# A change to a kernel

A Trainium2 kernel in raw Bass. Each change is traced through the code before it is run; then its result is given, and at the end why.

## The inputs

From the reference program:

~~~python
kernel_name = 'mk_xattn_ffn_d1_seqx_r4_0ca18f'
~~~

The reference program's inputs, by name, type and shape:

~~~text
x: float32 [16, 128, 1024]
ctx_4096: float32 [16, 128, 1024]
L0_xattn_Wq: float32 [512, 128]
L0_xattn_Wk: float32 [512, 128]
L0_xattn_Wv: float32 [512, 128]
L0_xattn_Wo: float32 [128, 512]
L0_xattn_bo: float32 [128]
L0_xattn_g: float32 [1, 128, 1]
L0_ffn_Wq: float32 [64, 1024]
L0_ffn_Wr: float32 [48, 64]
L0_ffn_aux_keys: float32 [256, 64]
L0_ffn_aux_values: float32 [256, 1024]
L0_ffn_Wvd: float32 [64, 1024]
L0_ffn_Wvu: float32 [1024, 64]
L0_ffn_Wu1: float32 [256, 1024]
L0_ffn_bu1: float32 [256]
L0_ffn_Wu2: float32 [1, 256]
L0_ffn_bu2: float32 [1]
L0_ffn_gate_w1: float32 []
L0_ffn_gate_bias: float32 []
L0_ffn_log_rel: float32 [256]
~~~

## The kernel

This version passes the check below. Parts that the changes do not touch are left out, as marked.

~~~python
import concourse.bass as bass
from concourse import mybir
from contextlib import ExitStack
F32 = mybir.dt.float32
F32R = mybir.dt.float32r
ALU = mybir.AluOpType
ACT = mybir.ActivationFunctionType
AX = mybir.AxisListType.X
P = 128
B = 16
C = 128
N = 1024
H, DH = 8, 64
HD = H * DH
T = HD // P
J = N // P
HALF = N // 2
PAIR = 2 * H
EARLY = 8
YB = 4
BY_VECTOR = 2
BLK = 32
QUAD = P // BLK
MOVED = 16 * QUAD * QUAD
LN_EPS = 1e-5
NORM_FLOOR = 1e-24
BOT, RDIM, NSLOT, TOPK, VB = 64, 48, 256, 8, 64
UH = N // 4
UQ = UH + BOT
NEG = -3.0e38
TAU_LOW, TAU_HIGH, EARLY_EXIT = 0.5, 2.0, 0.05
def wait(engine, sem, value):
    if value > 0:
        engine.wait_ge(sem, value)
def place(h):
    return (h % 2) * (H // 2) + h // 2
def attention_ffn_kernel(nc, x, ctx_rows, ctx_cols, WqT_raw, WkT_raw, Wv_rows, WoT_rows, bo_row, g_col, Wuq_cols,
# ... lines 38 to 40 left out
    with ctx:
        def sb(name, shape, dt=F32, scope=ctx):
            return scope.enter_context(nc.sbuf_tensor(name, shape, dt))
        def sem(name):
            return ctx.enter_context(nc.semaphore(name))
        X = sb("x_all", [P, B, N])
# ... lines 47 to 52 left out
        VV = sb("VV", [P, NSLOT // P, P])
# ... lines 54 to 92 left out
        U = sb("U", [P, H, C], scope=att)
# ... lines 94 to 129 left out
        top8 = sb("top8", [P, 2, TOPK], scope=ffn)
        replaced = sb("replaced", [P, NSLOT], scope=ffn)
        outside = sb("outside", [P, NSLOT], scope=ffn)
        logits = sb("logits", [P, 2, NSLOT], scope=ffn)
        nlmax = sb("nlmax", [P, 2], scope=ffn)
        w_sb = sb("w_sb", [P, 2, NSLOT], scope=ffn)
        wsum = sb("wsum", [P, B, 1], scope=ffn)
        wrec = sb("wrec", [P, B, 1], scope=ffn)
        oscale = sb("oscale", [P, B, 1], scope=ffn)
# ... lines 139 to 142 left out
        gate = sb("gate", [P, B, 1], scope=ffn)
        ffn.close()
        y_out = q_hd
        def ps(name, shape):
            return ctx.enter_context(nc.psum_tensor(name, shape, F32))
# ... lines 148 to 153 left out
        def k_psum(b, i):
            return q_slot if b == 0 and i % 2 else k_slot
        def unit_psum(b):
            return gm if b < EARLY else turn[:, b % 2 * HALF:(b % 2 + 1) * HALF]
        def early_step(b, i):
            return 4 * (b - B - 1) + i
        small = [gm[:, :], ob[:, :]]
        w_psum = turn[:, 0:NSLOT]
        z_psum = turn[:, HALF:HALF + C]
        def score_psum(b):
            return k_slot[:, b * HALF:(b + 1) * HALF] if b < 2 else small[b % 2]
        def query_psum(b):
            return q_slot[:, b % 2 * HALF:b % 2 * HALF + P] if b >= B - 2 else small[b % 2][:, 0:P]
        def queries(b):
            if b == B:
                return range(B - 2, B)
            return range(2 * (b - EARLY - 1), 2 * (b - EARLY))
        logtotal_psum = gm[:, HALF - 1:HALF]
        k_weights_in = sem("k_weights_in")
        q_weights_in = sem("q_weights_in")
        head_weights_in = sem("head_weights_in")
        ident_in = sem("ident_in")
        side_in = sem("side_in")
        table_in = sem("table_in")
        log_rel_in = sem("log_rel_in")
        x_in = [sem(f"x_in{k}") for k in range(2)]
        ctx_loaded = sem("ctx_loaded")
# ... lines 181 to 184 left out
        out_stored = [sem(f"out_stored{k}") for k in range(YB)]
# ... lines 186 to 268 left out
        gate_done = sem("gate_done")
        scores = sem("scores")
        top_step = sem("top_step")
        masked = sem("masked")
        outside_done = sem("outside_done")
        logits_ready = sem("logits_ready")
# ... lines 275 to 283 left out
        f_scaled = sem("f_scaled")
        wrec_done = sem("wrec_done")
        oscale_done = sem("oscale_done")
        y_ready = sem("y_ready")
        y_last = sem("y_last")
        block = ctx.enter_context(nc.Block())
        PERIODS = B + 3
        TABLES, FFN_DMAS = 5, 5
        def has(b):
            return 0 <= b < B
        @block.sync
        def _(sp):
            def load_ctx(b):
                wait(sp, ctx_hi_done, b)
                wait(sp, ctx_lo_done, b)
                sp.dma_start(ctx_in[:, :], ctx_rows[b]).then_inc(ctx_loaded, 16)
            def load_ctxT(b):
                wait(sp, g_prod, 2 * (b - 1))
                sp.dma_start(ctxT[:, b % 2, :, :], ctx_cols[b]).then_inc(ctxT_in[b % 2], 16)
            def load_x(b):
                sp.dma_start(X[:, b, :], x[b]).then_inc(x_in[b % 2], 16)
            def move_k(b, half):
                sp.wait_ge(k_T, 4 * b + 2 * half + 2)
                wait(sp, g_prod, 2 * (b - 1) + half + 1)
                for q in range(QUAD):
                    for a in range(QUAD):
                        sp.dma_start(ekT[q * BLK:(q + 1) * BLK, 2 * half:2 * half + 2, a, :],
                                     kt[a * BLK:(a + 1) * BLK, 2 * half:2 * half + 2,
                                        q * J * BLK:(q + 1) * J * BLK]).then_inc(k_moved[half], 16)
            sp.dma_start(WkT_in, WkT_raw).then_inc(k_weights_in, 16)
            load_ctx(0)
            load_x(0)
            sp.dma_start(WqT_in, WqT_raw).then_inc(q_weights_in, 16)
            sp.dma_start(Wv_in, Wv_rows).then_inc(head_weights_in, 16)
            sp.dma_start(WoT_in, WoT_rows).then_inc(head_weights_in, 16)
            load_ctxT(0)
            load_ctx(1)
            load_x(1)
            sp.dma_start(ident[:, :], identity).then_inc(ident_in, 16)
            sp.dma_start(bo_bc[:, :], bo_row.broadcast_to([P, C])).then_inc(side_in, 16)
            sp.dma_start(g_in[:, :], g_col).then_inc(side_in, 16)
            load_ctxT(1)
            for b in range(B):
# ... lines 327 to 334 left out
            for half in range(2):
                sp.wait_ge(k_moved[half], MOVED * B)
            sp.dma_start(Wuq_in[:, :, :], Wuq_cols).then_inc(wuq_in, 16)
            sp.dma_start(bu1[:, :], bu1_row.broadcast_to([P, UH])).then_inc(ffn_in, 16)
            sp.wait_ge(q_prod, 4 * B)
            sp.wait_ge(g_prod, 2 * B)
            sp.wait_ge(m_prod, B)
            for src, dst in ((Wu2_row.broadcast_to([P, UH]), Wu2[:, :]),
                             (bu2_row.broadcast_to([P, 1]), bu2[:, :]),
                             (gate_w_row.broadcast_to([P, 1]), gate_w[:, :]),
                             (gate_b_row.broadcast_to([P, 1]), gate_b[:, :])):
                sp.dma_start(dst, src).then_inc(ffn_in, 16)
            sp.dma_start(WvuT_in[:, :], WvuT_raw).then_inc(wvu_in, 16)
            for b in range(B - BY_VECTOR):
                sp.wait_ge(y_ready, b + 1)
                sp.dma_start(out[b], y_out[:, b % YB, :]).then_inc(out_stored[b % YB], 16)
            for n, b in enumerate(range(B - BY_VECTOR, B)):
                for half in range(2):
                    cols = slice(half * HALF, (half + 1) * HALF)
                    sp.wait_ge(y_last, 2 * n + half + 1)
                    sp.dma_start(out[b][:, cols], y_out[:, b % YB, cols]).then_inc(out_stored[b % YB], 16)
            for k in range(YB):
                sp.wait_ge(out_stored[k], 16 * (B // YB + (k >= YB - BY_VECTOR)))
        @block.tensor
        def _(pe):
            def product(dst, lhs, rhs):
                nc.tensor.matmul(dst, lhs[0], rhs[0], start=True, stop=False)
                nc.tensor.matmul(dst, lhs[1], rhs[0], start=False, stop=False)
                return nc.tensor.matmul(dst, lhs[0], rhs[1], start=False, stop=True)
            def k_tile(b, i):
                pe.wait_ge(ctx_lo_done, b + 1)
                wait(pe, k_exp, 4 * b + i - (b == 0))
                for n in range(2):
                    cols = slice(n * HALF, (n + 1) * HALF)
                    last = product(k_psum(b, i)[:, cols], [w[:, i * P:(i + 1) * P] for w in WkT],
                                   [ctx_hi[:, b % 2, cols], ctx_lo[:, b % 2, cols]])
                last.then_inc(k_prod, 1)
            def q_pair(b, i):
                pe.wait_ge(x_split, b + 1)
                wait(pe, q_sub, 4 * b + i)
                for n in range(2):
                    rows = slice((2 * i + n) * P, (2 * i + n + 1) * P)
                    last = product(q_slot[:, n * HALF:(n + 1) * HALF],
                                   [xn_hi[:, b % 2, rows], xn_lo[:, b % 2, rows]], [w[:, :] for w in WqT])
                last.then_inc(q_prod, 1)
            def q_turn(b, i):
                pe.wait_ge(q_mul, 4 * b + i + 1)
                for t in range(T):
                    for n in range(2):
                        last = nc.tensor.transpose(turn[:, (2 * t + n) * P:(2 * t + n + 1) * P],
                                                   qs_sb[:, i % 2, n * HALF + t * P:n * HALF + (t + 1) * P],
                                                   ident[:, :])
                last.then_inc(q_T, 1)
            def g_part(b, half, js):
                if js[0] == 0:
                    pe.wait_ge(k_moved[half], MOVED * (b + 1))
                    if half == 0:
                        pe.wait_ge(ctxT_in[b % 2], 16 * (b // 2 + 1))
                        wait(pe, mt_copied, b)
                cols = slice(half * 2 * P, (half + 1) * 2 * P)
                for j in js:
                    last = nc.tensor.matmul(gm[:, cols], ctxT[:, b % 2, j, :], ekT[:, 2 * half:2 * half + 2, :, j * BLK:(j + 1) * BLK],
                                            start=(j == 0), stop=(j == J - 1))
                if js[-1] == J - 1:
                    last.then_inc(g_prod, 1)
            def m_product(b):
                pe.wait_ge(g_copied, b + 1)
                for h in range(H):
                    r = DH * (h % 2)
                    last = nc.tensor.matmul(gm[r:r + DH, (h // 2) * C:(h // 2 + 1) * C],
                                            g_sb[:, h * DH:(h + 1) * DH], U[:, place(h), :], start=True, stop=True)
                last.then_inc(m_prod, 1)
# ... lines 407 to 420 left out
            def o_turn(b):
                pe.wait_ge(o_scaled, b + 1)
                for j in range(J):
                    last = nc.tensor.transpose(turn[:, j * P:(j + 1) * P], o_sb[:, b % 2, j, :], ident[:, :])
                last.then_inc(o_T, 1)
            def head_products():
                pe.wait_ge(head_weights_in, 16 * 2)
                for h in range(H):
                    r = DH * (h % 2)
                    last = nc.tensor.matmul(turn[:, place(h) * C:(place(h) + 1) * C], Wv_in[r:r + DH, h // 2, :],
                                            WoT_in[r:r + DH, h // 2, :], start=True, stop=True)
                last.then_inc(u_prod, 1)
            def value_products():
                pe.wait_ge(table_in, 16 * TABLES)
                for s in range(NSLOT // P):
                    for j in range(J):
                        last = nc.tensor.matmul(ob[:, s * VB:(s + 1) * VB], valuesT[:, j, s * P:(s + 1) * P],
                                                WvdT[:, j, :], start=(j == 0), stop=(j == J - 1))
                last.then_inc(vv_prod, 1)
                nc.tensor.matmul(ob[0:RDIM, NSLOT:2 * NSLOT], WrT, keysT, start=True, stop=True).then_inc(rk_prod, 1)
            def score_product():
                pe.wait_ge(vv_copied, 1)
                pe.wait_ge(rk_copied, 1)
                nc.tensor.matmul(ob[0:BOT, 0:NSLOT], Wr_in, rkT, start=True, stop=True).then_inc(b1_prod, 1)
            def h_transpose(b, k):
                pe.wait_ge(h_done, b + 1)
                wait(pe, hT_hi_done, b - 1)
                wait(pe, hT_lo_done, b - 1)
                for j in range(J):
                    last = nc.tensor.transpose(slot[k][:, j * P:(j + 1) * P], hbuf[:, k, j * P:(j + 1) * P],
                                               ident[:, :])
                last.then_inc(h_T, 1)
# ... lines 453 to 461 left out
                        last = nc.tensor.matmul(dst[:, 0:UQ], hT[a][:, k, j, :], WuqT[c][:, j, :],
                                                start=(j == 0 and n == 0), stop=(j == J - 1 and n == 2))
                last.then_inc(units_prod, 1)
            def query_transpose(b, k):
                pe.wait_ge(rows_copied, max(b, EARLY - 1) + 1)
                wait(pe, query_done, b - 1)
                nc.tensor.transpose(query_psum(b), q_rows[:, b, :], ident[:, :]).then_inc(rows_T, 1)
            def score(b):
                pe.wait_ge(query_done, b + 1)
                wait(pe, logits_ready, b - 1)
                nc.tensor.matmul(score_psum(b), query[:, b, :], scoreB[:, :], start=True, stop=True).then_inc(scores, 1)
            def hidden_step(b):
                if b == EARLY + 5:
                    pe.wait_ge(logsum_done, 1)
                    pe.wait_ge(query_done, 2 * (b - EARLY - 1))
                    nc.tensor.matmul(logtotal_psum, ones[:, :], logsum[:, :], start=True, stop=True).then_inc(logtotal, 1)
                if b + 1 < B:
                    if b == 0:
                        pe.wait_ge(q_sub, 4 * B)
                    h_transpose(b + 1, (b + 1) % 2)
                if b < B:
                    if b == 0:
                        pe.wait_ge(mt_copied, B)
                        pe.wait_ge(wuq_hi, 1)
                        pe.wait_ge(wuq_lo, 1)
                    if b == EARLY:
                        pe.wait_ge(x1_done, B)
                    if b < B - 1:
                        hidden_products(b, b % 2)
                if b > EARLY:
                    if b == EARLY + 1:
                        pe.wait_ge(units_biased, EARLY)
                        pe.wait_ge(o_copied, 2 * B)
                        pe.wait_ge(query_ones, 1)
                    if b == EARLY + 5:
                        pe.wait_ge(normv_step, 1)
                    for n in queries(b):
                        query_transpose(n, n % 2)
                if b == B - 2:
                    pe.wait_ge(log_rel_in, 16 * 2)
                    for n in range(2):
                        score(n)
                if b == B - 1:
                    hidden_products(b, b % 2)
                    pe.wait_ge(query_done, B - 2)
                    for n in range(2, 4):
                        score(n)
            copies = {q_turn: (q_copied, 4), o_turn: (x1_done, 1)}
            used = []
            def take_turn(user, b, i=0):
                if used:
                    before, n = used.pop()
                    pe.wait_ge(copies[before][0], n)
                used.append((user, copies[user][1] * b + i + 1))
# ... lines 516 to 563 left out
            def w_transpose(b, k):
                pe.wait_ge(w_done, b + 1)
                wait(pe, wT_copied, b)
                for s in range(NSLOT // P):
                    last = nc.tensor.transpose(w_psum[:, s * C:(s + 1) * C], w_sb[:, k, s * P:(s + 1) * P],
                                               ident[:, :])
                last.then_inc(w_T, 1)
            def z_product(b, k):
                pe.wait_ge(wT_copied, b + 1)
                wait(pe, z_split, b)
                for s in range(NSLOT // P):
                    last = nc.tensor.matmul(z_psum, VV[:, s, :], wT[:, k, s, :], start=(s == 0),
                                            stop=(s == NSLOT // P - 1))
                last.then_inc(z_prod, 1)
            def f_product(b, k):
                pe.wait_ge(z_split, b + 1)
                if b == 0:
                    pe.wait_ge(logits_ready, 2)
                wait(pe, f_scaled, b - 1)
                for n in range(2):
                    cols = slice(n * HALF, (n + 1) * HALF)
                    nc.tensor.matmul(slot[k][:, cols], zT[:, k, :], WvuT_hi[:, cols], start=True, stop=False)
                    last = nc.tensor.matmul(slot[k][:, cols], zT[:, k, :], WvuT_lo[:, cols], start=False, stop=True)
                last.then_inc(f_prod, 1)
            pe.wait_ge(units_biased, B)
            pe.wait_ge(rows_copied, B)
            pe.wait_ge(query_done, B)
            pe.wait_ge(wvu_hi, 1)
# ... lines 592 to 602 left out
        def _(act):
            def ctx_high(b):
                act.wait_ge(ctx_loaded, 16 * (b + 1))
                wait(act, k_prod, 4 * (b - 1))
                nc.scalar.copy(ctx_hi[:, b % 2, :], ctx_in[:, :]).then_inc(ctx_hi_done, 1)
            def x_layernorm(b):
                act.wait_ge(x_rstd, b + 1)
                act.wait_ge(x_nb, b + 1)
                wait(act, x_split, b)
                nc.scalar.activation(xn[:, :], X[:, b, :], ACT.Identity, bias=nb[:, :],
                                     scale=rstd[:, :]).then_inc(x_norm, 1)
            def x_high(b):
                act.wait_ge(x_norm, b + 1)
                wait(act, q_prod, 4 * (b - 1))
                nc.scalar.copy(xn_hi[:, b % 2, :], xn[:, :]).then_inc(x_hi, 1)
            def k_exponential(b, i):
                act.wait_ge(k_max, 4 * b + i + 1)
                wait(act, k_T, 4 * b + i - 1)
                wait(act, krec_done, b - 1)
                nc.scalar.activation(ek[:, i % 2, :], k_psum(b, i)[:, :], ACT.Exp, bias=nkm[:, i:i + 1],
                                     accum_out=ksum[:, b % 2, i:i + 1]).then_inc(k_exp, 1)
            def g_copy(b):
                act.wait_ge(g_prod, 2 * (b + 1))
                wait(act, m_prod, b)
                nc.scalar.copy(g_sb[:, :], gm[:, :]).then_inc(g_copied, 1)
            def q_exponential(b, i):
                act.wait_ge(q_sub, 4 * b + i + 1)
                nc.scalar.activation(qs_sb[:, i % 2, :], qs_sb[:, i % 2, :], ACT.Exp).then_inc(q_exp, 1)
            def q_copy(b, i):
                act.wait_ge(q_T, 4 * b + i + 1)
                wait(act, o_prod, 4 * (b - 1) + i + 1)
                nc.scalar.copy(q_hd[:, :, 2 * i * P:2 * (i + 1) * P],
                               turn[:, :].rearrange("p (t n) -> p t n", t=T)).then_inc(q_copied, 1)
            def o_copy(b, half):
                act.wait_ge(o_prod, 4 * b + 2 * (half + 1))
                wait(act, o_T, b - 1)
                wait(act, l2_sum, 2 * b)
                nc.scalar.copy(o_sb[:, b % 2, 4 * half:4 * half + 4, :],
                               ob[:, :].rearrange("p (j c) -> p j c", c=C)).then_inc(o_copied, 1)
            def o_square(b, half):
                act.wait_ge(o_copied, 2 * b + half + 1)
                wait(act, rn_pow, b)
                wait(act, o_T, b)
                for j in range(4 * half, 4 * half + 4):
                    last = nc.scalar.activation(o_sb[:, (b + 1) % 2, j, :], o_sb[:, b % 2, j, :], ACT.Square,
                                                accum_out=l2[:, j:j + 1])
                last.then_inc(l2_sum, 1)
            def mt_scale(b):
                act.wait_ge(m_prod, b + 1)
                act.wait_ge(kscale_done, b + 1)
                wait(act, o_prod, 4 * (b - 1))
                for t in range(T):
                    last = nc.scalar.mul(mt_sb[:, b % 2, t, :], gm[:, t * C:(t + 1) * C], kscale[:, t:t + 1])
                last.then_inc(mt_copied, 1)
            def h_scale(b, k):
                act.wait_ge(nb2_done, b + 1)
                wait(act, h_T, b - 1)
                wait(act, y_done, b - 1)
                nc.scalar.activation(hbuf[:, k, :], X[:, b, :], ACT.Identity, bias=nb2[:, b, :],
                                     scale=rstd2[:, b, :]).then_inc(h_done, 1)
            def hT_high(b, k):
                act.wait_ge(h_T, b + 1)
                wait(act, units_prod, b - 1)
                nc.scalar.copy(hT[0][:, k, :, :], slot[k][:, :].rearrange("p (j c) -> p j c", j=J)).then_inc(hT_hi_done, 1)
            def unit_gelu(b, k):
                act.wait_ge(units_biased, b + 1)
                nc.scalar.activation(units[:, k, :], units[:, k, :], ACT.Gelu_apprx_tanh).then_inc(gelu_done, 1)
            def unit_sum(b, k):
                act.wait_ge(gelu_weighted, b + 1)
                nc.scalar.activation(units[:, k, :], units[:, k, :], ACT.Identity,
                                     accum_out=learned[:, b, :]).then_inc(learned_done, 1)
            def hidden_step(b):
                if b == 0:
                    act.wait_ge(q_prod, 4 * B)
                    act.wait_ge(m_prod, B)
                    hT_high(0, 0)
                if b + 1 < B:
                    hT_high(b + 1, (b + 1) % 2)
                if has(b - 1):
                    unit_gelu(b - 1, (b - 1) % 2)
                if b + 2 < B:
                    h_scale(b + 2, b % 2)
                if b == EARLY + 3:
                    act.wait_ge(varh_step, 2)
                    nc.scalar.activation(logv[:, :], varh[:, :], ACT.Ln, bias=ones[:, 0:1]).then_inc(logv_done, 1)
                if 0 < b < B:
                    unit_sum(b - 1, (b - 1) % 2)
# ... lines 690 to 697 left out
            for b in range(PERIODS):
                p, o, e = b - 1, b - 2, b - 3
                for i in range(4):
# ... lines 701 to 751 left out
                    if b == B and i == 3:
                        for half in range(2):
                            act.wait_ge(k_moved[half], MOVED * B)
                        h_scale(0, 0)
                        h_scale(1, 1)
# ... lines 757 to 760 left out
            def softmax_exp(b, k):
                act.wait_ge(logits_ready, b + 1)
                wait(act, w_T, b - 1)
                nc.scalar.activation(w_sb[:, k, :], logits[:, k, :], ACT.Exp, bias=nlmax[:, k:k + 1],
                                     accum_out=wsum[:, b, :]).then_inc(w_done, 1)
            def wT_copy(b, k):
                act.wait_ge(w_T, b + 1)
                wait(act, z_prod, b - 1)
                nc.scalar.copy(wT[:, k, :, :].rearrange("p s c -> p (s c)"), w_psum).then_inc(wT_copied, 1)
            def zT_copy(b, k):
                act.wait_ge(z_prod, b + 1)
                wait(act, f_prod, b - 1)
                nc.scalar.copy(zT[:, k, :], z_psum).then_inc(z_copied, 1)
            def f_scale(b, k):
                act.wait_ge(oscale_done, b // 2 + 1)
                act.wait_ge(f_prod, b + 1)
                wait(act, out_stored[b % YB], 16 * (b // YB))
                nc.scalar.mul(y_out[:, b % YB, :], slot[k][:, :], oscale[:, b, :]).then_inc(f_scaled, 1)
            for i in range(1, B + 2 + BY_VECTOR):
                if has(i - 1):
                    softmax_exp(i - 1, (i - 1) % 2)
                if i == 1:
                    unit_sum(B - 1, (B - 1) % 2)
                    act.wait_ge(learned_done, B)
                    act.wait_ge(half3_done, 1)
                    nc.scalar.activation(ga[:, :], learned[:, :, 0], ACT.Tanh, bias=half3[:, 0:1],
                                         scale=0.5).then_inc(gate_tanh, 1)
                if i == 2:
                    act.wait_ge(gate_arg, 1)
                    nc.scalar.activation(gb[:, :], ga[:, :], ACT.Tanh, bias=half3[:, 2:3],
                                         scale=half3[:, 1:2]).then_inc(gate_tanh, 1)
                if 0 <= i - 4 < B - BY_VECTOR:
                    f_scale(i - 4, i % 2)
                if has(i - 2):
                    zT_copy(i - 2, i % 2)
                if has(i - 1):
                    wT_copy(i - 1, (i - 1) % 2)
        @block.gpsimd
        def _(pool):
            def ctx_low(b):
                pool.wait_ge(ctx_hi_done, b + 1)
                nc.gpsimd.tensor_tensor(ctx_lo[:, b % 2, :], ctx_in[:, :], ctx_hi[:, b % 2, :].bitcast(F32),
                                        ALU.subtract).then_inc(ctx_lo_done, 1)
            def rstd_pow(b):
                pool.wait_ge(x_mv, b + 1)
                wait(pool, x_norm, b)
                wait(pool, x_nb, b)
                nc.gpsimd.tensor_scalar(ve[:, :], mv1[:, 1:2], LN_EPS, None, ALU.add).then_inc(x_ve, 1)
                pool.wait_ge(x_ve, b + 1)
                nc.gpsimd.tensor_tensor(rstd[:, :], ve[:, :], half_neg[:, 0:1], ALU.pow).then_inc(x_rstd, 1)
            def x_low(b):
                pool.wait_ge(x_hi, b + 1)
                nc.gpsimd.tensor_tensor(xn_lo[:, b % 2, :], xn[:, :], xn_hi[:, b % 2, :].bitcast(F32),
                                        ALU.subtract).then_inc(x_split, 1)
            def q_scale(b, i):
                pool.wait_ge(q_rec, 4 * b + i + 1)
                e = qs_sb[:, i % 2, :].rearrange("p (m d) -> p m d", d=DH)
                nc.gpsimd.tensor_tensor(e, e, qrec[:, i % 2, :].unsqueeze(2).broadcast_to([P, PAIR, DH]),
                                        ALU.mult).then_inc(q_mul, 1)
            def mt_bias(b):
                pool.wait_ge(mt_copied, b + 1)
                pool.wait_ge(bo_halved, 1)
                nc.gpsimd.tensor_tensor(mt_sb[:, b % 2, 0, :], mt_sb[:, b % 2, 0, :], bo_bc[:, :],
                                        ALU.add).then_inc(mt_biased, 1)
            def norm_scale(b):
                pool.wait_ge(l2_sum, 2 * (b + 1))
                nc.gpsimd.tensor_scalar(l2c[:, :], l2[:, :], NORM_FLOOR, None, ALU.max).then_inc(l2_clamped, 1)
                pool.wait_ge(l2_clamped, b + 1)
                nc.gpsimd.tensor_tensor(rn[:, :], l2c[:, :], half_neg[:, 0:J], ALU.pow).then_inc(rn_pow, 1)
                pool.wait_ge(rn_pow, b + 1)
                nc.gpsimd.tensor_tensor(o_sb[:, b % 2, :, :], o_sb[:, b % 2, :, :],
                                        rn[:, :].unsqueeze(2).broadcast_to([P, J, C]), ALU.mult).then_inc(o_scaled, 1)
            def rstd2_pow(b):
                pool.wait_ge(mv2_done, b + 1)
                nc.gpsimd.tensor_scalar(ve2[:, :], mv2[:, b, 1:2], LN_EPS, None, ALU.add).then_inc(ve2_done, 1)
                pool.wait_ge(ve2_done, b + 1)
                nc.gpsimd.tensor_tensor(rstd2[:, b, :], ve2[:, :], half_neg[:, 0:1], ALU.pow).then_inc(rstd2_done, 1)
            def hidden_sum(b):
                pool.wait_ge(h_done, b + 1)
                nc.gpsimd.tensor_tensor(X[:, b, :], X[:, b, :], hbuf[:, b % 2, :], ALU.add).then_inc(y_done, 1)
            nc.gpsimd.memset(half_neg[:, :], -0.5).then_inc(consts, 1)
            nc.gpsimd.memset(ones[:, :], 1.0).then_inc(consts, 1)
            pool.wait_ge(consts, 2)
            nc.gpsimd.memset(scoreB[BOT:P, :], 0.0).then_inc(score_zeros, 1)
            pool.wait_ge(score_zeros, 1)
            rstd_pow(0)
            x_low(0)
            ctx_low(1)
            nc.gpsimd.dma_start(valuesT, values_cols).then_inc(table_in, 16)
            nc.gpsimd.dma_start(WvdT, Wvd_cols).then_inc(table_in, 16)
            nc.gpsimd.dma_start(keysT, keysT_raw).then_inc(table_in, 16)
            nc.gpsimd.dma_start(WrT, WrT_raw).then_inc(table_in, 16)
            nc.gpsimd.dma_start(Wr_in, Wr_raw).then_inc(table_in, 16)
            for n in range(2):
                nc.gpsimd.dma_start(scoreB[BOT:BOT + 1, n * NSLOT:(n + 1) * NSLOT], log_rel_row).then_inc(log_rel_in, 16)
            for b in range(PERIODS):
                p, o, e = b - 1, b - 2, b - 3
                for i in range(4):
# ... lines 859 to 871 left out
                    if i == 3 and 0 < b < B:
                        x_low(b)
                    if b == B and i == 3:
                        for half in range(2):
                            pool.wait_ge(k_moved[half], MOVED * B)
                        nc.gpsimd.memset(q_rows[:, :, BOT:P], 1.0).then_inc(query_ones, 1)
                    if early_step(b, i) >= 0:
                        hidden_sum(early_step(b, i))
            rstd2_pow(B - 1)
            for b in range(EARLY, B):
                hidden_sum(b)
                if b == EARLY + 2:
                    pool.wait_ge(wvu_hi, 1)
                    nc.gpsimd.tensor_tensor(WvuT_lo[:, :], WvuT_in[:, :], WvuT_hi[:, :].bitcast(F32),
                                            ALU.subtract).then_inc(wvu_lo, 1)
            for b in range(B - BY_VECTOR):
                pool.wait_ge(f_scaled, b + 1)
                pool.wait_ge(y_done, b + 1)
                nc.gpsimd.tensor_tensor(y_out[:, b % YB, :], y_out[:, b % YB, :], X[:, b, :],
                                        ALU.add).then_inc(y_ready, 1)
        @block.vector
        def _(dve):
            V = nc.vector
            def x_statistics(b):
                dve.wait_ge(x_in[b % 2], 16 * (b // 2 + 1))
                for s in range(2):
                    V.bn_stats(st1[:, 6 * s:6 * s + 6], X[:, b, s * HALF:(s + 1) * HALF]).then_inc(x_stats, 1)
                dve.wait_ge(x_stats, 2 * (b + 1))
                wait(dve, x_nb, b)
                wait(dve, x_rstd, b)
                V.bn_aggr(mv1[:, :], st1[:, :]).then_inc(x_mv, 1)
            def x_bias(b):
                dve.wait_ge(x_rstd, b + 1)
                wait(dve, x_norm, b)
                V.scalar_tensor_tensor(nb[:, :], mv1[:, 0:1], -1.0, rstd[:, :], ALU.mult,
                                       ALU.mult).then_inc(x_nb, 1)
            def k_maximum(b, i):
                dve.wait_ge(k_prod, 4 * b + i + 1)
                V.tensor_reduce(nkm[:, i:i + 1], k_psum(b, i)[:, :], AX, ALU.max, negate=True).then_inc(k_max, 1)
            def k_turn(b, i):
                dve.wait_ge(k_exp, 4 * b + i + 1)
                wait(dve, k_moved[i // 2], MOVED * b)
                V.transpose(kt[:, i, :], ek[:, i % 2, :]).then_inc(k_T, 1)
            def k_scale(b):
                dve.wait_ge(k_exp, 4 * (b + 1))
                V.reciprocal(krec[:, :], ksum[:, b % 2, :]).then_inc(krec_done, 1)
                dve.wait_ge(krec_done, b + 1)
                wait(dve, mt_copied, b)
                V.tensor_scalar_mul(kscale[:, :], krec[:, :], float(DH) ** -0.5).then_inc(kscale_done, 1)
            def q_shift(b, i):
                n = 4 * b + i
                q = q_slot[:, :].rearrange("p (m d) -> p m d", d=DH)
                dve.wait_ge(q_prod, n + 1)
                wait(dve, q_sub, n)
                V.tensor_reduce(qm[:, :], q, AX, ALU.max).then_inc(q_max, 1)
                dve.wait_ge(q_max, n + 1)
                wait(dve, q_T, n - 1)
                V.tensor_tensor(qs_sb[:, i % 2, :].rearrange("p (m d) -> p m d", d=DH), q,
                                qm[:, :].unsqueeze(2).broadcast_to([P, PAIR, DH]), ALU.subtract).then_inc(q_sub, 1)
            def q_reciprocal(b, i):
                n = 4 * b + i
                dve.wait_ge(q_exp, n + 1)
                wait(dve, q_rec, n)
                V.tensor_reduce(qsum[:, :], qs_sb[:, i % 2, :].rearrange("p (m d) -> p m d", d=DH), AX,
                                ALU.add).then_inc(q_sum, 1)
                dve.wait_ge(q_sum, n + 1)
                wait(dve, q_mul, n - 1)
                V.reciprocal(qrec[:, i % 2, :], qsum[:, :]).then_inc(q_rec, 1)
            def residual(b):
                dve.wait_ge(o_T, b + 1)
                V.scalar_tensor_tensor(X[:, b, :], turn[:, :], gs[:, :], X[:, b, :], ALU.mult,
                                       ALU.add).then_inc(x1_done, 1)
            def statistics(b):
                dve.wait_ge(x1_done, b + 1)
                wait(dve, mv2_done, b)
                for s in range(2):
                    V.bn_stats(st2[:, 6 * s:6 * s + 6], X[:, b, s * HALF:(s + 1) * HALF]).then_inc(stats2, 1)
                dve.wait_ge(stats2, 2 * (b + 1))
                V.bn_aggr(mv2[:, b, :], st2[:, :]).then_inc(mv2_done, 1)
            def scale_bias(b):
                dve.wait_ge(rstd2_done, b + 1)
                dve.wait_ge(mv2_done, b + 1)
                V.scalar_tensor_tensor(nb2[:, b, :], mv2[:, b, 0:1], -1.0, rstd2[:, b, :], ALU.mult,
                                       ALU.mult).then_inc(nb2_done, 1)
            def hT_low(b, k):
                dve.wait_ge(hT_hi_done, b + 1)
                wait(dve, units_prod, b - 1)
                V.tensor_tensor(hT[1][:, k, :, :], slot[k][:, :].rearrange("p (j c) -> p j c", j=J),
                                hT[0][:, k, :, :].bitcast(F32), ALU.subtract).then_inc(hT_lo_done, 1)
            def unit_bias(b, k):
                dve.wait_ge(units_prod, b + 1)
                wait(dve, learned_done, b - 1)
                V.tensor_tensor(units[:, k, :], unit_psum(b)[:, 0:UH], bu1[:, :], ALU.add).then_inc(units_biased, 1)
            def query_rows(b):
                V.tensor_copy(q_rows[:, b, 0:BOT], unit_psum(b)[:, UH:UQ]).then_inc(rows_copied, 1)
            def query_copy(b, k):
                dve.wait_ge(rows_T, b + 1)
                V.tensor_copy(query[:, b, :], query_psum(b)).then_inc(query_done, 1)
            def unit_weights(b, k):
                dve.wait_ge(gelu_done, b + 1)
                V.tensor_tensor(units[:, k, :], units[:, k, :], Wu2[:, :], ALU.mult).then_inc(gelu_weighted, 1)
            def log_mean():
                dve.wait_ge(logtotal, 1)
                V.tensor_scalar(logmean[:, :], logtotal_psum, 1.0 / (B * C), 1e-6, ALU.mult, ALU.add).then_inc(normv_step, 1)
                dve.wait_ge(normv_step, 1)
                V.reciprocal(logrec[:, :], logmean[:, :]).then_inc(normv_step, 1)
                dve.wait_ge(normv_step, 2)
                V.tensor_scalar(varh[:, :], logv[:, :], logrec[:, :], 0.5, ALU.mult, ALU.mult).then_inc(normv_step, 1)
                dve.wait_ge(normv_step, 3)
                V.tensor_scalar_add(normv[:, :], varh[:, :], 1.25).then_inc(normv_step, 1)
            def gate_argument():
                dve.wait_ge(normv_step, 4)
                dve.wait_ge(gate_tanh, 1)
                V.scalar_tensor_tensor(gb[:, :], ga[:, :], 1.25, normv[:, :], ALU.mult, ALU.add).then_inc(gate_step, 1)
                dve.wait_ge(gate_step, 1)
                V.tensor_scalar(ga[:, :], gb[:, :], 0.0, 5.0, ALU.max, ALU.min).then_inc(gate_step, 1)
                dve.wait_ge(gate_step, 2)
                V.tensor_scalar(gb[:, :], ga[:, :], -TAU_LOW, 1.0 / (TAU_HIGH - TAU_LOW), ALU.add,
                                ALU.mult).then_inc(gate_step, 1)
                dve.wait_ge(gate_step, 3)
                V.tensor_scalar(ga[:, :], gb[:, :], 0.0, 1.0, ALU.max, ALU.min).then_inc(gate_arg, 1)
            def gate_value():
                dve.wait_ge(gate_tanh, 2)
                V.tensor_scalar(ga[:, :], gb[:, :], 0.5, 0.5, ALU.mult, ALU.add).then_inc(gate_step, 1)
                dve.wait_ge(gate_step, 4)
                V.scalar_tensor_tensor(gate[:, :, 0], ga[:, :], EARLY_EXIT, ga[:, :], ALU.is_ge,
                                       ALU.mult).then_inc(gate_done, 1)
            def top(b, k):
                dve.wait_ge(scores, b + 1)
                wait(dve, masked, b)
                V.max(top8[:, k, :], score_psum(b)[:, 0:NSLOT]).then_inc(top_step, 1)
                dve.wait_ge(top_step, 2 * b + 1)
                V.match_replace(replaced[:, :], top8[:, k, :], score_psum(b)[:, 0:NSLOT], NEG).then_inc(top_step, 1)
                dve.wait_ge(top_step, 2 * b + 2)
                V.tensor_tensor(outside[:, :], replaced[:, :], score_psum(b)[:, 0:NSLOT],
                                ALU.is_equal).then_inc(outside_done, 1)
                dve.wait_ge(outside_done, b + 1)
                wait(dve, w_done, b - 1)
                V.scalar_tensor_tensor(logits[:, k, :], outside[:, :], NEG, score_psum(b)[:, NSLOT:2 * NSLOT], ALU.mult,
                                       ALU.add).then_inc(masked, 1)
                dve.wait_ge(masked, b + 1)
                V.tensor_reduce(nlmax[:, k:k + 1], logits[:, k, :], AX, ALU.max, negate=True).then_inc(logits_ready, 1)
            def output_scale(b):
                dve.wait_ge(w_done, b + 2)
                V.reciprocal(wrec[:, b:b + 2, :], wsum[:, b:b + 2, :]).then_inc(wrec_done, 1)
                dve.wait_ge(wrec_done, b // 2 + 1)
                dve.wait_ge(gate_done, 1)
                V.tensor_tensor(oscale[:, b:b + 2, :], wrec[:, b:b + 2, :], gate[:, b:b + 2, :],
                                ALU.mult).then_inc(oscale_done, 1)
            def z_low(b, k):
                dve.wait_ge(z_copied, b + 1)
                V.tensor_tensor(zT[VB:P, k, :], z_psum[VB:P, :], zT[VB:P, k, :].bitcast(F32),
                                ALU.subtract).then_inc(z_split, 1)
            def finish(b, k):
                dve.wait_ge(oscale_done, b // 2 + 1)
                dve.wait_ge(f_prod, b + 1)
                dve.wait_ge(y_done, b + 1)
                wait(dve, out_stored[b % YB], 16 * (b // YB))
                for half in range(2):
                    cols = slice(half * HALF, (half + 1) * HALF)
                    V.scalar_tensor_tensor(y_out[:, b % YB, cols], slot[k][:, cols], oscale[:, b, :], X[:, b, cols],
                                           ALU.mult, ALU.add).then_inc(y_last, 1)
            def hidden_step(b):
                if b == 0:
                    dve.wait_ge(ffn_in, 16 * FFN_DMAS)
                    for half in range(2):
                        dve.wait_ge(k_moved[half], MOVED * B)
                    hT_low(0, 0)
                if b + 1 < B:
                    hT_low(b + 1, (b + 1) % 2)
                if b == B - 1:
                    top(0, 0)
                    for n in queries(b):
                        query_copy(n, n % 2)
                if b == B:
                    top(1, 1)
                if has(b - 1):
                    unit_weights(b - 1, (b - 1) % 2)
                if b < B:
                    unit_bias(b, b % 2)
                    query_rows(b)
                if b > EARLY and b != B - 1:
                    for n in queries(b):
                        query_copy(n, n % 2)
            def weights_low(weights, raw, done):
                dve.wait_ge(done, 1)
                V.tensor_tensor(weights[1][:, :], raw, weights[0][:, :].bitcast(F32), ALU.subtract).then_inc(done, 1)
            weights_low(WkT, WkT_in, k_weights)
            dve.wait_ge(ctx_hi_done, 1)
            V.tensor_tensor(ctx_lo[:, 0, :], ctx_in[:, :], ctx_hi[:, 0, :].bitcast(F32),
                            ALU.subtract).then_inc(ctx_lo_done, 1)
# ... lines 1063 to 1104 left out
            last.then_inc(half3_done, 1)
            V.tensor_tensor(varh[:, :], mv2[:, :, 1], rstd2[:, :, 0], ALU.mult).then_inc(varh_step, 1)
            dve.wait_ge(varh_step, 1)
            V.tensor_tensor(varh[:, :], varh[:, :], rstd2[:, :, 0], ALU.mult).then_inc(varh_step, 1)
            for b in range(EARLY, B + 1):
                if b == EARLY + 1:
                    dve.wait_ge(wvu_in, 16)
                    V.tensor_copy(WvuT_hi[:, :], WvuT_in[:, :]).then_inc(wvu_hi, 1)
                if b == EARLY + 4:
                    dve.wait_ge(logv_done, 1)
                    V.reduce_sum(logsum[:, :], logv[:, :], AX).then_inc(logsum_done, 1)
                if b == EARLY + 5:
                    log_mean()
                hidden_step(b)
            for i in range(1, B + 2):
                if 2 <= i < B:
                    top(i, i % 2)
                if i == 1:
                    gate_argument()
                if i == 2:
                    gate_value()
                if has(i - 2):
                    z_low(i - 2, i % 2)
                if has(i - 2) and i % 2 == 0:
                    output_scale(i - 2)
            for b in range(B - BY_VECTOR, B):
                finish(b, b % 2)
INPUTS = ["x", "ctx_4096", "L0_xattn_Wq", "L0_xattn_Wk", "L0_xattn_Wv", "L0_xattn_Wo", "L0_xattn_bo", "L0_xattn_g",
          "L0_ffn_Wq", "L0_ffn_Wr", "L0_ffn_aux_keys", "L0_ffn_aux_values", "L0_ffn_Wvd", "L0_ffn_Wvu",
          "L0_ffn_Wu1", "L0_ffn_bu1", "L0_ffn_Wu2", "L0_ffn_bu2", "L0_ffn_gate_w1", "L0_ffn_gate_bias",
          "L0_ffn_log_rel"]
def layouts(a):
    import numpy as np
    def tiles(m):
        return m.reshape(-1, P, m.shape[1]).transpose(1, 0, 2)
    def row(name):
        return a[name].reshape(1, -1)
# ... lines 1142 to 1167 left out
def kernel(**inputs):
    import numpy as np
    import concourse.bacc as bacc
    from concourse.bass_utils import run_bass_kernel_spmd
    nc = bacc.Bacc("TRN2", target_bir_lowering=False, num_devices=1)
    arrays = {n: np.ascontiguousarray(a) for n, a in layouts({n: np.asarray(inputs[n]) for n in INPUTS}).items()}
    aps = {n: nc.dram_tensor(n, a.shape, mybir.dt.from_np(a.dtype), kind="ExternalInput").ap()
           for n, a in arrays.items()}
    out = nc.dram_tensor("out", (B, C, N), F32, kind="ExternalOutput").ap()
    attention_ffn_kernel(nc, out=out, **aps)
    r = run_bass_kernel_spmd(nc, [arrays], core_ids=[0])
    return r.results[0]["out"]
~~~

## The check

Each version is built for the chip and then run in the instruction-level simulator with its race detector on. The run must end, and the outputs must be finite and agree with the reference within bounds. A version can fail by a data race, a semaphore race, a deadlock, NaN or inf, wrong values, a read of memory that it has not written, or a refusal by the build. The simulator fills memory that was never written with NaN and refuses most reads of bytes that still belong to an earlier tile.

## Change 1, to the kernel above

~~~diff
--- before.py
+++ after.py
@@ -18,7 +18,7 @@
 PAIR = 2 * H
 EARLY = 8
 YB = 4
-BY_VECTOR = 2
+BY_VECTOR = 4
 BLK = 32
 QUAD = P // BLK
 MOVED = 16 * QUAD * QUAD
@@ -468,7 +468,8 @@
                 nc.tensor.transpose(query_psum(b), q_rows[:, b, :], ident[:, :]).then_inc(rows_T, 1)
             def score(b):
                 pe.wait_ge(query_done, b + 1)
-                wait(pe, logits_ready, b - 1)
+                if b >= 4:
+                    pe.wait_ge(masked, b - 1)
                 nc.tensor.matmul(score_psum(b), query[:, b, :], scoreB[:, :], start=True, stop=True).then_inc(scores, 1)
             def hidden_step(b):
                 if b == EARLY + 5:
@@ -776,7 +777,7 @@
                 act.wait_ge(f_prod, b + 1)
                 wait(act, out_stored[b % YB], 16 * (b // YB))
                 nc.scalar.mul(y_out[:, b % YB, :], slot[k][:, :], oscale[:, b, :]).then_inc(f_scaled, 1)
-            for i in range(1, B + 2 + BY_VECTOR):
+            for i in range(1, B + 2):
                 if has(i - 1):
                     softmax_exp(i - 1, (i - 1) % 2)
                 if i == 1:
@@ -785,7 +786,7 @@
                     act.wait_ge(half3_done, 1)
                     nc.scalar.activation(ga[:, :], learned[:, :, 0], ACT.Tanh, bias=half3[:, 0:1],
                                          scale=0.5).then_inc(gate_tanh, 1)
-                if i == 2:
+                if i == 3:
                     act.wait_ge(gate_arg, 1)
                     nc.scalar.activation(gb[:, :], ga[:, :], ACT.Tanh, bias=half3[:, 2:3],
                                          scale=half3[:, 1:2]).then_inc(gate_tanh, 1)
@@ -878,17 +879,26 @@
                     if early_step(b, i) >= 0:
                         hidden_sum(early_step(b, i))
             rstd2_pow(B - 1)
+            def output_scale(b):
+                pool.wait_ge(wrec_done, b // 2 + 1)
+                pool.wait_ge(gate_done, 1)
+                nc.gpsimd.tensor_tensor(oscale[:, b:b + 2, :], wrec[:, b:b + 2, :], gate[:, b:b + 2, :],
+                                        ALU.mult).then_inc(oscale_done, 1)
             for b in range(EARLY, B):
                 hidden_sum(b)
                 if b == EARLY + 2:
                     pool.wait_ge(wvu_hi, 1)
                     nc.gpsimd.tensor_tensor(WvuT_lo[:, :], WvuT_in[:, :], WvuT_hi[:, :].bitcast(F32),
                                             ALU.subtract).then_inc(wvu_lo, 1)
+            output_scale(0)
             for b in range(B - BY_VECTOR):
+                if b % 2 == 0:
+                    output_scale(b + 2)
                 pool.wait_ge(f_scaled, b + 1)
                 pool.wait_ge(y_done, b + 1)
                 nc.gpsimd.tensor_tensor(y_out[:, b % YB, :], y_out[:, b % YB, :], X[:, b, :],
                                         ALU.add).then_inc(y_ready, 1)
+            output_scale(B - 2)
         @block.vector
         def _(dve):
             V = nc.vector
@@ -996,28 +1006,30 @@
                 dve.wait_ge(gate_step, 4)
                 V.scalar_tensor_tensor(gate[:, :, 0], ga[:, :], EARLY_EXIT, ga[:, :], ALU.is_ge,
                                        ALU.mult).then_inc(gate_done, 1)
-            def top(b, k):
+            def top_max(b):
                 dve.wait_ge(scores, b + 1)
+                V.max(top8[:, b % 2, :], score_psum(b)[:, 0:NSLOT]).then_inc(top_step, 1)
+            def top_replace(b):
+                dve.wait_ge(top_step, 2 * b + 1)
+                wait(dve, outside_done, b)
+                V.match_replace(replaced[:, :], top8[:, b % 2, :], score_psum(b)[:, 0:NSLOT], NEG).then_inc(top_step, 1)
+            def top_mask(b):
+                dve.wait_ge(top_step, 2 * b + 2)
                 wait(dve, masked, b)
-                V.max(top8[:, k, :], score_psum(b)[:, 0:NSLOT]).then_inc(top_step, 1)
-                dve.wait_ge(top_step, 2 * b + 1)
-                V.match_replace(replaced[:, :], top8[:, k, :], score_psum(b)[:, 0:NSLOT], NEG).then_inc(top_step, 1)
-                dve.wait_ge(top_step, 2 * b + 2)
                 V.tensor_tensor(outside[:, :], replaced[:, :], score_psum(b)[:, 0:NSLOT],
                                 ALU.is_equal).then_inc(outside_done, 1)
+            def top_logits(b):
                 dve.wait_ge(outside_done, b + 1)
                 wait(dve, w_done, b - 1)
-                V.scalar_tensor_tensor(logits[:, k, :], outside[:, :], NEG, score_psum(b)[:, NSLOT:2 * NSLOT], ALU.mult,
-                                       ALU.add).then_inc(masked, 1)
+                V.scalar_tensor_tensor(logits[:, b % 2, :], outside[:, :], NEG, score_psum(b)[:, NSLOT:2 * NSLOT],
+                                       ALU.mult, ALU.add).then_inc(masked, 1)
+            def logit_max(b):
                 dve.wait_ge(masked, b + 1)
-                V.tensor_reduce(nlmax[:, k:k + 1], logits[:, k, :], AX, ALU.max, negate=True).then_inc(logits_ready, 1)
-            def output_scale(b):
+                V.tensor_reduce(nlmax[:, b % 2:b % 2 + 1], logits[:, b % 2, :], AX, ALU.max,
+                                negate=True).then_inc(logits_ready, 1)
+            def weight_reciprocal(b):
                 dve.wait_ge(w_done, b + 2)
                 V.reciprocal(wrec[:, b:b + 2, :], wsum[:, b:b + 2, :]).then_inc(wrec_done, 1)
-                dve.wait_ge(wrec_done, b // 2 + 1)
-                dve.wait_ge(gate_done, 1)
-                V.tensor_tensor(oscale[:, b:b + 2, :], wrec[:, b:b + 2, :], gate[:, b:b + 2, :],
-                                ALU.mult).then_inc(oscale_done, 1)
             def z_low(b, k):
                 dve.wait_ge(z_copied, b + 1)
                 V.tensor_tensor(zT[VB:P, k, :], z_psum[VB:P, :], zT[VB:P, k, :].bitcast(F32),
@@ -1040,17 +1052,28 @@
                 if b + 1 < B:
                     hT_low(b + 1, (b + 1) % 2)
                 if b == B - 1:
-                    top(0, 0)
+                    top_max(0)
+                    top_replace(0)
                     for n in queries(b):
                         query_copy(n, n % 2)
+                    top_mask(0)
+                    top_max(1)
+                    top_logits(0)
                 if b == B:
-                    top(1, 1)
+                    top_replace(1)
+                    top_mask(1)
+                    top_logits(1)
                 if has(b - 1):
                     unit_weights(b - 1, (b - 1) % 2)
+                if b == B - 1:
+                    logit_max(0)
+                if b == B:
+                    logit_max(1)
+                    top_max(2)
                 if b < B:
                     unit_bias(b, b % 2)
                     query_rows(b)
-                if b > EARLY and b != B - 1:
+                if EARLY < b < B - 1:
                     for n in queries(b):
                         query_copy(n, n % 2)
             def weights_low(weights, raw, done):
@@ -1116,17 +1139,28 @@
                 if b == EARLY + 5:
                     log_mean()
                 hidden_step(b)
-            for i in range(1, B + 2):
-                if 2 <= i < B:
-                    top(i, i % 2)
-                if i == 1:
+            for i in range(2, B + 3):
+                if i < B:
+                    top_replace(i)
+                if i == 2:
+                    for n in queries(B):
+                        query_copy(n, n % 2)
+                if has(i - 3):
+                    z_low(i - 3, (i - 3) % 2)
+                if i < B:
+                    top_mask(i)
+                if i + 1 < B:
+                    top_max(i + 1)
+                if i < B:
+                    top_logits(i)
+                if i % 2 == 0 and i <= B:
+                    weight_reciprocal(i - 2)
+                if i < B:
+                    logit_max(i)
+                if i == 2:
                     gate_argument()
-                if i == 2:
+                if i == 3:
                     gate_value()
-                if has(i - 2):
-                    z_low(i - 2, i % 2)
-                if has(i - 2) and i % 2 == 0:
-                    output_scale(i - 2)
             for b in range(B - BY_VECTOR, B):
                 finish(b, b % 2)
 INPUTS = ["x", "ctx_4096", "L0_xattn_Wq", "L0_xattn_Wk", "L0_xattn_Wv", "L0_xattn_Wo", "L0_xattn_bo", "L0_xattn_g",
~~~

### Trace

1. The hunks, in diff order.
 - `BY_VECTOR` goes from 2 to 4. It sets loop bounds in sync (`out`, `y_last`, `out_stored`), ACT (`f_scale`), Pool (`y_ready`) and Vector (`finish`).
 - `score(b)`: the wait `logits_ready >= b-1` becomes `masked >= b-1`, for b >= 4 only. PSUM: `k_slot` halves, `gm`, `ob`.
 - ACT tail range becomes `range(1, B + 2)`, and the second gate tanh moves from i=2 to i=3.
 - Pool gains `output_scale` (`oscale`, `wrec`, `gate`; `oscale_done`), called for 0, for b+2 at even b, and for 14.
 - Vector: `top` splits into five functions, and `output_scale` shrinks to `weight_reciprocal`.
 - Vector `hidden_step(15)` and `hidden_step(16)` interleave these, and copies of queries 14 and 15 move to the tail.
 - Vector tail runs over `range(2, B + 3)`, with `z_low` one trip later.

2. Sync with `BY_VECTOR` = 4. Whole stores cover b=0..11, each behind `y_ready, b + 1`. Pool gives 12 increments. Half stores cover b=12..15 behind `y_last` 1..8, and `finish` gives 2 per batch, 8 in all. The last wait is `16 * (4 + (k >= 0))` = 80 for each k; each k gets three whole and two half stores, 5 x 16 = 80. The counts agree.

3. `finish(12)` waits `out_stored[0]` >= 48, met by the stores of 0, 4 and 8. Its other waits are `oscale_done` >= 7, `f_prod` >= 13 and `y_done` >= 13. `finish(15)` needs `oscale_done` >= 8 and `f_prod` >= 16. So `f_product` has to run for every b up to 15.

4. `score` without its wait for b=2 and 3. Does `score(2)` into `gm` overwrite something unread? The earlier users of `small[0]` are queries of even b up to 12 and `logtotal_psum`. PE has `pe.wait_ge(query_done, B - 2)` = 14 just before, so copies 0..13 are done. `logtotal_psum` was read before `normv_step` 1, which PE waits for at b=13. `score(3)` in `ob` is covered by the same 14. Closed.

5. `score(4)` waits `masked` >= 3, the increment of `top_logits(2)`. That one waited `outside_done` 3, and `top_mask(2)` waited `top_step` 6, which includes `top_max(2)` and `top_replace(2)`. All four readers of `gm` are finished. For b=15, `masked` 14 covers `top_logits(13)` likewise. Closed.

6. The Vector scratch buffers. `top_step` is 1, 2 for batch 0, then 3 (`top_max(1)`), 4, 5 (`top_max(2)`), 6, and so on; `top_replace(b)` waits 2b+1 and `top_mask(b)` waits 2b+2. `replaced` is rewritten after `outside_done` b, and `outside` after `masked` b. `top8` slot b%2 is rewritten by `top_max(b)` after `top_mask(b-1)` waited 2b, which covers `top_replace(b-2)`. `logits` slot b%2 is rewritten after `w_done` b-1, so `softmax_exp(b-2)` has read it and `nlmax`. No unordered pair appears.

7. Queries 14 and 15. PE transposes them in `hidden_step(16)` and then waits `query_done, B`. Vector copies them at i=2 after `top_replace(2)`, which needs `top_step` 5, so `scores` 3. PE issues `score(2)` in `hidden_step(15)`, before that wait. No cycle.

8. Tail, first trips. Vector i=2: `top_max(3)` needs `scores` 4 (prefetched), `top_logits(2)` needs `w_done` 1, and `weight_reciprocal(0)` needs `w_done` 2, which is `softmax_exp(1)` at ACT i=2. ACT reaches it after `wT_copy(0)`, which needs PE's `w_transpose(0)` after `query_done` 16, already possible. `gate_argument` closes i=2; ACT i=3 waits `gate_arg`, and `gate_value` at i=3 waits `gate_tanh` 2. Consistent.

9. From i=3 on, `top_max(i+1)` needs `score(i+1)` while only `z_low` up to i-3 is done. Whether PE orders its tail to suit is in the left-out lines 592 to 602, so that point stays open.

10. Pool. `output_scale(0)` needs `wrec_done` 1 and `gate_done` 1. At b=0 it then needs `wrec_done` 2, given at Vector i=4 after `w_done` 4; `softmax_exp(3)` at ACT i=4 precedes `f_scale(0)`. At b=10, `output_scale(12)` needs `wrec_done` 7, from Vector i=14. Calls are 0, 2, ..., 14, eight increments. Operands are SBUF only, so Pool may touch them. `f_scale(4)` at ACT i=8 needs `oscale_done` 3, made in Pool's trip b=2, which needs `f_scaled` 2 and `wrec_done` 3 beforehand. Closed.

11. ACT tail. `if 0 <= i - 4 < B - BY_VECTOR` now admits b=0..11, with the last at i=15. Range end 17 still covers `zT_copy(15)`. So `f_scaled`, whose printed increment is only `nc.scalar.mul(y_out...).then_inc(f_scaled, 1)`, ends at 12.

12. Who waits on `f_scaled`? Pool waits b+1 up to 12, fine. PE in `f_product` has `wait(pe, f_scaled, b - 1)`, untouched by the diff. Values:
 - b=2 waits 1, met by `f_scale(0)`.
 - b=8 waits 7, met by `f_scale(6)`.
 - b=13 waits 12, met by `f_scale(11)`.
 - b=14 waits 13; the total is 12.
 - b=15 waits 14; the total is 12.

13. Was this satisfiable before? With `BY_VECTOR` = 2, `f_scale` ran for b=0..13, total 14, exactly the b=15 demand. Now slot 0's previous reader for b=14 is `finish(12)`, which increments `y_last`, not `f_scaled`. Nothing printed lifts `f_scaled` beyond 12.

14. Can `f_product(14)` be skipped? `finish(14)` waits `f_prod` >= 15, and `f_prod` is incremented by `f_product` alone. PE stalls at `f_scaled >= 13`, Vector stalls at `finish(14)`, and sync stalls on `y_last` 5, since `finish(12)` and `finish(13)` give 4. ACT and Pool have no further producer of `f_scaled`. This is the unsatisfiable semaphore wait that the Trainium skill's page "Debugging Trainium Hangs" lists first among hang causes.

15. Weighing. The reordered top-8 chain, `score` and Pool's `oscale` close against printed lines. The PE tail order is unseen but can only add an earlier deadlock. The certain fault, on every schedule, is PE waiting for `f_scaled` 13 when only 12 increments exist. The forecast is a hang near the end of the tail, after batch 13's output product.

Verdict before the run: it deadlocks (chance of passing: 3 in 100).

### Result

The version deadlocked.

~~~text
DeadlockException: Deadlock detected!
simulate(): machine quiescent with 13 timeline(s) still parked — deadlock:
  Core 0: PE is stuck at I-4664 (Matmult, kernel.py:586): f_scaled (Sem218) is 12 and must be >= 13. Everything found on this core that adds to it has run; ACT I-6254 (Activation, kernel.py:779) is the last in program order.
  Core 0: PL is stuck at I-8874 (EventSemaphore, just after kernel.py:885): barrier_Pool_Activation_PE_DVE_SP_gather (Sem96) is 1 and must be >= 4. PE I-8867 (Drain, just after kernel.py:587) would add 1, but comes 10 instructions after I-4664, where PE is stuck; 2 more instructions would add to it.
  Core 0: DVE is stuck at I-8851 (EventSemaphore, just before kernel.py:1044): f_prod (Sem217) is 14 and must be >= 15. PE I-4667 (Matmult, kernel.py:587) would add 1, but comes 3 instructions after I-4664, where PE is stuck; 1 more instruction would add to it.
  Core 0: SP is stuck at I-770 (DMACopy, kernel.py:355): y_last (Sem222) is 4 and must be >= 5. DVE I-8852 (TensorScalarPtr, kernel.py:1044) would add 1, but comes 1 instruction after I-8851, where DVE is stuck; 3 more instructions would add to it.
  Core 0
~~~

## Trying a fix

Step 12 found this fault: PE's message, f_scaled 12 and must be >= 13, is f_product(14) asking for a thirteenth f_scale. From batch 14 on, the slot's previous reader is finish(b - 2), so y_last 2 and 4 have to release it.

~~~diff
--- before.py
+++ after.py
@@ -581,5 +581,6 @@
                 if b == 0:
                     pe.wait_ge(logits_ready, 2)
-                wait(pe, f_scaled, b - 1)
+                wait(pe, f_scaled, min(b - 1, B - BY_VECTOR))
+                wait(pe, y_last, 2 * (b - 1 - (B - BY_VECTOR)))
                 for n in range(2):
                     cols = slice(n * HALF, (n + 1) * HALF)
~~~

The f_scaled wait is capped at 12, and y_last waits of 2 and 4 order batches 14 and 15 behind finish(12) and finish(13). The risk is a cycle through finish, which follows z_low(15) on Vector; but y_last already stood at 4 while PE was stuck, so z_product(15) comes before f_product(14). Store counts stay at 80. What remains is a fault hidden in the last two batches, which looks unlikely. Chance of passing: 93 in 100.

The patched version passed the check.

The patched version passed, which bears out the count and shows that the new `y_last` waits close no cycle; it was not run on a chip. The patch cures the fault: PE now waits for both halves of the slot's real reader, and no part of the change is given up. One overlap stays closed: `finish(12)` stands after Vector's tail loop, so `f_product(14)` waits for `z_low(15)` too.

## Why change 1 failed

A wait that guards a reused slot has to rest on an increment that comes after the slot's last read, from that reader or from something ordered after it, and the semaphore has to reach the value without the waiting engine going on. The rule comes from the code's arithmetic and the message. Before the change, `BY_VECTOR` = 2 protected the wait: ACT read every slot that PE reused. A chip would hang too: the Trainium skill's page "Debugging Trainium Hangs" names unsatisfiable semaphore waits as a cause.

The trace in hindsight. Steps 11 and 12 decided it, and step 14 named the stalled waits.

Step 4 is false in "the earlier users of `small[0]` are queries of even b up to 12 and `logtotal_psum`": `unit_psum(b)` is also `gm` for b < 8, and before that `g_part` and `m_product` write it. The reads of the attention products are finished through `mt_copied, B`, and those of `unit_psum` through `units_biased, EARLY` and `max(b, EARLY - 1) + 1` on `rows_copied`, so its closing stands.

Step 9 left the PE tail order open. The first result settles that PE got past `f_product(13)`, and the pass of the patched version that the rest of the tail ends.

When a constant moves batches from one engine's consumer to another's, count the increments left on the old consumer's semaphore and compare them with every producer wait on it, especially the last trips; the wait that frees the slot has to rest on an increment by the new reader, or on another that comes after that reader.
